# A change to a kernel

A Trainium2 kernel in raw Bass. Each change is traced through the code before it is run; then its result is given, and at the end why.

## The inputs

The reference program's inputs, by name, type and shape:

~~~text
x: float32 [1250, 512]
src: int32 [20000]
dst: int32 [20000]
edge_attr_4: float32 [20000, 4]
edge_attr_8: float32 [20000, 8]
L0_gnn_Wq: float32 [512, 512]
L0_gnn_Wk: float32 [512, 512]
L0_gnn_Wv: float32 [512, 512]
L0_gnn_Wo: float32 [512, 512]
L0_gnn_ln1_g: float32 [512]
L0_gnn_ln1_b: float32 [512]
L0_gnn_ln2_g: float32 [512]
L0_gnn_ln2_b: float32 [512]
L0_gnn_W1: float32 [512, 256]
L0_gnn_b1: float32 [256]
L0_gnn_W2: float32 [256, 512]
L0_gnn_b2: float32 [512]
L0_ffn_gate_w: float32 [8, 512]
L0_ffn_gate_b: float32 [8]
L0_ffn_w1: float32 [8, 512, 2048]
L0_ffn_b1: float32 [8, 2048]
L0_ffn_w2: float32 [8, 2048, 512]
L0_ffn_b2: float32 [8, 512]
L1_gnn_W_up0: float32 [128, 128]
L1_gnn_W_up1: float32 [128, 128]
L1_gnn_W_mlp1: float32 [8, 64]
L1_gnn_W_mlp2: float32 [64, 64]
L1_gnn_W_mlp3: float32 [64, 64]
L1_gnn_W_mlp4: float32 [64, 512]
L1_gnn_W_out0: float32 [256, 128]
L1_gnn_W_out1: float32 [256, 128]
L1_ffn_Wr_sp: float32 [512, 8]
L1_ffn_br_sp: float32 [8]
L1_ffn_Wr_fq: float32 [512, 8]
L1_ffn_br_fq: float32 [8]
L1_ffn_Ws1: float32 [512, 256]
L1_ffn_bs1: float32 [256]
L1_ffn_Ws2: float32 [256, 512]
L1_ffn_bs2: float32 [512]
L1_ffn_W1_sp: float32 [8, 512, 256]
L1_ffn_b1_sp: float32 [8, 256]
L1_ffn_W2_sp: float32 [8, 256, 512]
L1_ffn_b2_sp: float32 [8, 512]
L1_ffn_W1_fq: float32 [8, 512, 256]
L1_ffn_b1_fq: float32 [8, 256]
L1_ffn_W2_fq: float32 [8, 256, 512]
L1_ffn_b2_fq: float32 [8, 512]
~~~

## The kernel

This version passes the check below. Parts that the changes do not touch are left out, as marked.

~~~python
import math
from contextlib import ExitStack
import concourse.bass as bass
from concourse import mybir
F32 = mybir.dt.float32
F16 = mybir.dt.float16
F32R = mybir.dt.float32r
I32 = mybir.dt.int32
U32 = mybir.dt.uint32
ALU = mybir.AluOpType
ACT = mybir.ActivationFunctionType
X_AXIS = mybir.AxisListType.X
NODES, DIM, EDGES = 1250, 512, 20000
P = 125
TILES = NODES // P
KC = DIM // 128
HEADS, DK = 8, 64
LANES, EPP = 128, 2
HALFB, BLOCKS, REGIONS, REGION, CRING = 64, 2 * TILES, 4, 1024, 8
# ... lines 20 to 22 left out
FILLS = 4
# ... lines 24 to 27 left out
ETILES = GROUPS * EPP
# ... lines 29 to 35 left out
EXPERTS = 8
# ... lines 37 to 58 left out
def gnn_moe_gnn_moe(nc, I, out):
# ... lines 60 to 91 left out
    with top:
        sb = tile_in(top)
        X = sb("X", [P, TILES, DIM])
# ... lines 95 to 97 left out
        before = sb("before", [128, 128])
# ... lines 99 to 105 left out
        def front(KT, V):
            with ExitStack() as st:
# ... lines 108 to 146 left out
                with nc.Block() as block:
                    @block.sync
                    def _(sp):
# ... lines 150 to 156 left out
                        part = ETILES // FILLS
                        for f in range(FILLS):
                            sp.dma_start(whole[:, part * f:part * (f + 1), :], fill[:]).then_inc(filled, 16)
# ... lines 160 to 165 left out
                        for i, name in enumerate(("L0_gnn_Wq", "L0_gnn_Wk", "L0_gnn_Wv")):
# ... lines 167 to 174 left out
                    def _(pool):
# ... lines 176 to 196 left out
                        for c in range(ECOLS):
                            for part, (c0, c1) in enumerate(EDGE_PARTS):
                                if c == c0:
                                    pool.wait_ge(pos_ready, part + 1)
# ... lines 201 to 211 left out
                    def _(dve):
# ... lines 213 to 226 left out
                        step(nc.vector.tensor_tensor(oh[:], ge[:, 0:BLOCKS, :], ge[:, 1:BLOCKS + 1, :], ALU.subtract))
# ... lines 228 to 238 left out
                        step(nc.vector.tensor_tensor(start[:], start[:], grp[:], ALU.subtract))
                        step(nc.vector.scalar_tensor_tensor(out=base[:], in0=start[:], scalar=float(GROUP),
                                                            in1=ps[:, TOTALS[0], 0:BLOCKS], op0=ALU.mult, op1=ALU.add))
                        for c0, c1 in EDGE_PARTS:
                            mine, wide = slice(c0, c1), [LANES, BLOCKS, c1 - c0]
                            step(nc.vector.tensor_tensor(tmp[:, :, mine], cum[:, :, mine], base[:].unsqueeze(2).to_broadcast(wide), ALU.add))
                            step(nc.vector.tensor_tensor(tmp[:, :, mine], tmp[:, :, mine], oh[:, :, mine], ALU.mult))
                            step(nc.vector.tensor_reduce(posF[:, mine], tmp[:, :, mine].rearrange("p b c -> p c b"), X_AXIS, ALU.add))
# ... lines 247 to 260 left out
                        step(nc.vector.reciprocal(rstd[:], root[:]))
                        for t in range(TILES):
                            nc.vector.tensor_scalar(X[:, t, :], X[:, t, :], mv[:, t, 0:1], rstd[:, t:t + 1],
                                                    ALU.subtract, ALU.mult).then_inc(applied, 1)
# ... lines 265 to 285 left out
                        for m in range(KC * len(CHUNKS)):
# ... lines 287 to 289 left out
                            for half in range(2):
                                mine, others = slice(DK * half, DK * (half + 1)), slice(DK * (1 - half), DK * (2 - half))
                                last = nc.vector.tensor_tensor(KT[others, 2 * j + half, c0:c0 + cn], ps[mine, n % 8, 0:cn],
                                                               KT[mine, 2 * j + half, c0:c0 + cn].bitcast(F32), ALU.subtract)
                            last.then_inc(moved, 1)
                    @block.tensor
                    def _(pe):
# ... lines 297 to 309 left out
                        for n, (which, j, c0, cn) in enumerate(jobs):
# ... lines 311 to 325 left out
                    def _(act):
# ... lines 327 to 336 left out
                        for n, (which, j, c0, cn) in enumerate(jobs):
# ... lines 338 to 350 left out
        def layer_norm(src, dst, gain=None, shift=None, add_to=None, turned_to=None, chunks=None, pool_work=None):
            with ExitStack() as st:
# ... lines 353 to 361 left out
                with nc.Block() as block:
# ... lines 363 to 372 left out
                    def _(dve):
# ... lines 374 to 381 left out
                        step(nc.vector.reciprocal(rstd[:], root[:]))
                        if gain is None:
                            for t in range(TILES):
                                nc.vector.tensor_scalar(dst[:, t, :], src[:, t, :], mv[:, t, 0:1], rstd[:, t:t + 1],
                                                        ALU.subtract, ALU.mult).then_inc(applied, 1)
                        else:
                            dve.wait_ge(params, 32)
                            for t in range(TILES):
                                step(nc.vector.scalar_tensor_tensor(out=dst[:, t, :], in0=src[:, t, :], scalar=mv[:, t, 0:1],
                                                                    in1=gainB[:], op0=ALU.subtract, op1=ALU.mult))
# ... lines 392 to 424 left out
        def query_tiles(stack):
# ... lines 426 to 436 left out
            def split(pool, i, par):
# ... lines 438 to 443 left out
                nc.gpsimd.tensor_tensor(QS[par][:, 1, :, 0:P], QF[:], QS[par][:, 0, :, 0:P].bitcast(F32),
                                        ALU.subtract).then_inc(upper_ready, 1)
# ... lines 446 to 448 left out
        def count_edges(LA, stage, split):
# ... lines 450 to 452 left out
            with ExitStack() as st:
# ... lines 454 to 471 left out
                with nc.Block() as block:
# ... lines 473 to 492 left out
                    def _(dve):
# ... lines 494 to 496 left out
                        nc.vector.tensor_tensor(local[:].rearrange("p (g t) -> p g t", t=EPP),
                                                RECS[:, :, 1].rearrange("p (g t) -> p g t", t=EPP),
                                                low[:].unsqueeze(2).to_broadcast([128, GROUPS, EPP]), ALU.subtract)
# ... lines 500 to 506 left out
                        def one_hots(g, k):
# ... lines 508 to 511 left out
                            nc.vector.tensor_tensor(ohD[:, EPP * k:EPP * (k + 1), :],
                                                    nodes16[:, 0:2 * HALFB].unsqueeze(1).to_broadcast([128, EPP, 2 * HALFB]),
                                                    key16[:, bass.ds(g, 1), :].rearrange("p a t -> p (a t)")
                                                    .unsqueeze(2).to_broadcast([128, EPP, 2 * HALFB]), ALU.is_equal)
# ... lines 516 to 545 left out
                    def _(act):
                        act.wait_ge(numbered, 1)
                        act.sem_inc(evicted, REGIONS)
                        for b in range(BLOCKS):
# ... lines 550 to 561 left out
                            if b + REGIONS < BLOCKS:
                                act.wait_ge(logged, 2 * (b + 1))
                                nc.scalar.activation(ps[:, first:first + HALFN], zeros[:, 0:1].to_broadcast([128, HALFN]),
                                                     ACT.Copy).then_inc(evicted, 1)
        def attend(KT, V, LA, T, QS, tiles_scored, q_split, stage, split):
            with ExitStack() as st:
# ... lines 568 to 572 left out
                S = sb("S", [P, 2, NODES])
                PT = sb("PT", [P, 4, TILES, P])
                mx, z, rz = sb("mx", [P, 2, HEADS]), sb("z", [P, 2, HEADS]), sb("rz", [P, HEADS])
# ... lines 576 to 587 left out
                with nc.Block() as block:
# ... lines 589 to 601 left out
                    def _(pe):
                        def scores(par, h, pairs):
                            if h == 0:
                                pe.wait_ge(q_split[par], pairs)
                            for c0, cn in CHUNKS:
                                for part in range(2):
                                    last = nc.tensor.matmul(score_ps[:P, c0:c0 + cn], QS[par][:, part, h, 0:P],
                                                            KT[:, h, c0:c0 + cn], start=part == 0, stop=part == 1)
# ... lines 610 to 619 left out
                        def values(par, q, part):
                            for s in range(TILES // 2 * part, TILES // 2 * (part + 1)):
# ... lines 622 to 626 left out
                            if part == 1:
# ... lines 628 to 635 left out
                        def step(r, par, h, earlier, after):
                            i = 2 * r + par
                            n = HEADS * i + h
                            if after >= 2:
                                pe.wait_ge(masked, n + 2)
                                ahead = (HEADS * par + h + 2) // HEADS
                                scores(ahead % 2, (h + 2) % HEADS, r + 1 + ahead // 2)
                            if earlier >= 2:
                                if h % 2 == 0:
                                    pe.wait_ge(copied, 2 * n)
                                if h == 2:
                                    pe.wait_ge(normed, i + 1)
                                values(par if h >= 2 else 1 - par, (h // 2 - 1) % PAIRS, h % 2)
                                if h == 1:
                                    spread_inverse(1 - par, i)
                            if after >= 1:
                                pe.wait_ge(copied, 2 * (n + 1))
                                pe.wait_ge(probs_ready, n + 2)
                                turn((h + 1) % HEADS)
# ... lines 655 to 665 left out
                        for part in range(2):
                            values(1, PAIRS - 1, part)
                        spread_inverse(1, TILES)
                    @block.vector
                    def _(dve):
# ... lines 671 to 673 left out
                        def mask(n, par, h, pairs):
# ... lines 675 to 678 left out
                            nc.vector.tensor_tensor_reduce(
                                out=S[:, h % 2, :], in0=score_ps[:P, 0:NODES], in1=LA[:, 2 * pairs - 2 + par, :],
                                scale=1.0, scalar=-3e38, op0=ALU.add, op1=ALU.max,
                                accum_out=mx[:, par, h:h + 1]).then_inc(masked, 1)
                            dve.wait_ge(masked, n + 1)
                            nc.vector.tensor_scalar(mx[:, par, h:h + 1], mx[:, par, h:h + 1], -1.0, None,
# ... lines 685 to 697 left out
                        def step(r, par, h, earlier, after):
                            i = 2 * r + par
                            n = HEADS * i + h
                            if after >= 2:
                                dve.wait_ge(turned, 2 * (n + 1))
                                ahead = (HEADS * par + h + 2) // HEADS
                                mask(n + 2, ahead % 2, (h + 2) % HEADS, r + 1 + ahead // 2)
                            if h == 1 and earlier >= 2:
                                normalise(i - 1, 1 - par)
                            if after >= 1:
                                if earlier >= 3:
                                    dve.wait_ge(valued, pairs_before(r, par, h))
                                copy(n + 1, h + 1)
                            if h == 3 and i + 1 < TILES:
                                deepen(i + 1)
                            if h == HEADS - 1:
                                dve.wait_ge(probs_ready, n + 1)
                                nc.vector.reciprocal(rz[:], z[:, par, :]).then_inc(inverse, 1)
                                nc.vector.tensor_scalar(has[:], mx[:, par, h:h + 1], 1e20, None, ALU.is_lt).then_inc(inverse, 1)
                                dve.wait_ge(inverse, 3 * i + 2)
                                nc.vector.tensor_scalar(rz_wide[:], rz[:].unsqueeze(2).to_broadcast([P, HEADS, DK]),
                                                        has[:], None, ALU.mult).then_inc(inverse, 1)
# ... lines 720 to 727 left out
                    def _(act):
                        def exp(n, par, h):
                            act.wait_ge(shifted, n + 1)
                            nc.scalar.activation(S[:, h % 2, :], S[:, h % 2, :], ACT.Exp, bias=mx[:, par, h:h + 1],
# ... lines 732 to 742 left out
                        def step(r, par, h, earlier, after):
                            n = 2 * HEADS * r + HEADS * par + h
                            if h == 1 and earlier >= 2:
                                lift(2 * r + par - 1, 1 - par)
                            if after >= 2:
                                ahead = (HEADS * par + h + 2) // HEADS
                                exp(n + 2, ahead % 2, (h + 2) % HEADS)
                            if after >= 1:
                                if earlier >= 3:
                                    act.wait_ge(valued, pairs_before(r, par, h))
                                copy(n + 1, h + 1)
                        exp(0, 0, 0)
                        exp(1, 0, 1)
                        copy(0, 0)
                        two_tiles(0, step, True, False)
                        with act.Fori(1, TILES // 2 - 1) as r:
                            two_tiles(r, step, False, False)
                        two_tiles(TILES // 2 - 1, step, False, True)
# ... lines 761 to 766 stand in the diff
                    "wo_in", "w1_in", "w2_in", "ln1_in", "ln2_in", "b2_in", "small_in", "last_rows_in")
                x_parts = ((0, 2), (2, 5), (5, TILES))
                x_in = sems_in(st)(*[f"x_in{i}" for i in range(len(x_parts))])
                small_turned, small_ready = sems_in(st)("small_turned", "small_ready")
                mixed, stats1, root1, steps, normed1 = sems_in(st)("mixed", "stats1", "root1", "steps", "normed1")
                turned1, moved1, lifted, relued, lowered = sems_in(st)("turned1", "moved1", "lifted", "relued", "lowered")
                stats2, root2, stats3, root3, scaled3 = sems_in(st)("stats2", "root2", "stats3", "root3", "scaled3")
                residual, shifted_x, normed3, turned3, moved3, gated = sems_in(st)(
                    "residual", "shifted_x", "normed3", "turned3", "moved3", "gated")
                summed1, summed2, logits_in, exped = sems_in(st)("summed1", "summed2", "logits_in", "exped")
                Wo, W1, W2 = sb("Wo", [128, KC, DIM]), sb("W1d", [128, KC, 256]), sb("W2d", [128, 2, DIM])
                g1, s1, g2, s2, b2 = (sb(n, [P, DIM]) for n in ("g1", "s1", "g2", "s2", "b2d"))
                braw, Wraw, bT, Wg = sb("braw", [2, 128]), sb("Wraw", [EXPERTS, DIM]), sb("bT", [128, 2]), sb("Wg", [128, KC, EXPERTS])
                biasB = sb("gate_bias", [P, EXPERTS])
                R1, R1b = sb("R1", [P, 2, DIM]), sb("R1b", [P, 2, DIM])
                U, U2 = sb("U", [P, DIM]), sb("U2", [P, DIM])
                R1T, hT, NT = sb("R1T", [128, 2, KC, P]), sb("hTd", [128, 2, 2, P]), sb("NTd", [128, 2, KC, P])
                st6, mv = sb("st6", [P, 3, 6]), sb("mv", [P, 3, 2, 2])
                root, rstd = sb("root", [P, 3, 2]), sb("rstd", [P, 3, 2])
                shift3 = sb("shift3", [P, 2])
                mx, zs, lg = sb("mx", [P, TILES]), sb("zs", [P, TILES]), sb("lg", wide)
                mix_ps, turn_ps, hid_ps = pb("mix_ps", [128, 2, 512]), pb("turn1_ps", [128, 512]), pb("hid_ps", [128, 512])
                y_ps, turn3_ps, gate_ps = pb("y_ps", [128, 512]), pb("turn3_ps", [128, 512]), pb("gate_ps", [128, 512])
                with nc.Block() as block:
                    @block.sync
                    def _(sp):
# ... lines 793 to 797 left out
                        sp.dma_start(biasB[:], row(I["L0_ffn_gate_b"]).broadcast_to([P, EXPERTS])).then_inc(small_in, 16)
# ... lines 799 to 804 left out
                        for i, (t0, t1) in enumerate(x_parts):
                            sp.dma_start(N[0:120, t0:t1, :], whole_x[0:120, t0:t1, :]).then_inc(x_in[i], 16)
                        sync_work(sp)
                    @block.gpsimd
                    def _(pool):
                        pool_work(pool)
                        pool.wait_ge(b2_in, 16)
                        for t in range(TILES):
                            pool.wait_ge(normed1, t + 1)
# ... lines 814 to 819 left out
                            for i, (t0, t1) in enumerate(x_parts):
                                if t == t0:
# ... lines 822 to 824 left out
                    def _(pe):
                        def mix(t):
                            if t == 0:
                                pe.wait_ge(wo_in, 16)
                            if t >= 2:
                                pe.wait_ge(summed1, t - 1)
                            for k in range(KC):
                                last = nc.tensor.matmul(mix_ps[:P, t % 2, :], FT[:, k, P * t:P * (t + 1)], Wo[:, k, :],
                                                        start=k == 0, stop=k == KC - 1)
                            last.then_inc(mixed, 1)
                        def turn1(t):
                            pe.wait_ge(normed1, t + 1)
# ... lines 837 to 855 left out
                                pe.wait_ge(w2_in, 16)
                            pe.wait_ge(relued, 2 * (t + 1))
                            if t >= 1:
                                pe.wait_ge(summed2, t)
                            for m in range(2):
                                last = nc.tensor.matmul(y_ps[:P, :], hT[:, t % 2, m, :], W2[:, m, :], start=m == 0, stop=m == 1)
                            last.then_inc(lowered, 1)
                        def turn3(t):
                            pe.wait_ge(normed3, t + 1)
                            if t >= 1:
                                pe.wait_ge(moved3, t)
                            for k in range(KC):
                                last = nc.tensor.transpose(turn3_ps[:, P * k:P * (k + 1)], N[:, t, 128 * k:128 * (k + 1)],
                                                           ident[:P, :P])
                            last.then_inc(turned3, 1)
                        def gate(t):
                            pe.wait_ge(moved3, t + 1)
                            for k in range(KC):
                                last = nc.tensor.matmul(gate_ps[:P, EXPERTS * t:EXPERTS * (t + 1)], NT[:, t % 2, k, :], Wg[:, k, :],
# ... lines 875 to 880 stand in the diff
                            last = nc.tensor.transpose(hid_ps[:, 256 + EXPERTS * k:256 + EXPERTS * (k + 1)],
                                                       Wraw[:, 128 * k:128 * (k + 1)], ident[:EXPERTS, :EXPERTS])
                        last.then_inc(small_turned, 1)
                        pe.wait_ge(small_ready, 2)
# ... lines 885 to 892 stand in the diff
                                turn3(s - 3)
                            if s <= TILES:
                                lower(s - 1)
                            if 3 <= s < TILES + 3:
                                gate(s - 3)
                    @block.scalar
                    def _(act):
                        def sqrt(which, t, have, done):
                            act.wait_ge(have, t + 1)
                            nc.scalar.activation(root[:, which, t % 2:t % 2 + 1], mv[:, which, t % 2, 1:2], ACT.Sqrt,
                                                 bias=tiny[:P, :]).then_inc(done, 1)
                        def back1(t):
                            act.wait_ge(turned1, t + 1)
                            if t >= 2:
                                act.wait_ge(lifted, t - 1)
                            nc.scalar.activation(R1T[:, t % 2], turn_ps[:, 0:KC * P].rearrange("p (k c) -> p k c", k=KC),
                                                 ACT.Copy).then_inc(moved1, 1)
                        def relu(t):
                            act.wait_ge(lifted, t + 1)
# ... lines 912 to 918 left out
                            nc.scalar.activation(N[:, t, :], X[:, t, :], ACT.Identity, scale=rstd[:, 2, t % 2:t % 2 + 1],
                                                 bias=shift3[:, t % 2:t % 2 + 1]).then_inc(normed3, 1)
                        def back3(t):
                            act.wait_ge(turned3, t + 1)
                            if t >= 2:
                                act.wait_ge(gated, t - 1)
                            nc.scalar.activation(NT[:, t % 2], turn3_ps[:, 0:KC * P].rearrange("p (k c) -> p k c", k=KC),
                                                 ACT.Copy).then_inc(moved3, 1)
                        act.wait_ge(small_turned, 1)
                        nc.scalar.activation(bT[:], hid_ps[:, 0:2], ACT.Copy).then_inc(small_ready, 1)
                        nc.scalar.activation(Wg[:], hid_ps[:, 256:256 + KC * EXPERTS].rearrange("p (k e) -> p k e", k=KC),
                                             ACT.Copy).then_inc(small_ready, 1)
                        act.wait_ge(small_ready, 2)
                        sqrt(0, 0, stats1, root1)
                        for s in range(1, TILES + 4):
                            if s <= TILES:
                                back1(s - 1)
                            if 2 <= s < TILES + 2:
                                sqrt(1, s - 2, stats2, root2)
# ... lines 938 to 951 stand in the diff
                        def moments(which, t, src, done):
                            step(nc.vector.bn_stats(st6[:, which, :], src))
                            nc.vector.bn_aggr(mv[:, which, t % 2, :], st6[:, which, :]).then_inc(done, 1)
                        def inverse(which, t, done):
                            dve.wait_ge(done, t + 1)
# ... lines 957 to 962 stand in the diff
                            inverse(0, t, root1)
                            if t == 0:
                                dve.wait_ge(ln1_in, 32)
                            step(nc.vector.scalar_tensor_tensor(out=U[:], in0=U[:], scalar=mv[:, 0, t % 2, 0:1], in1=g1[:],
                                                                op0=ALU.subtract, op1=ALU.mult))
                            if t >= 2:
                                dve.wait_ge(turned1, t - 1)
                                dve.wait_ge(residual, t - 1)
                            nc.vector.scalar_tensor_tensor(out=R1[:, t % 2, :], in0=U[:], scalar=rstd[:, 0, t % 2:t % 2 + 1],
                                                           in1=s1[:], op0=ALU.mult, op1=ALU.add).then_inc(normed1, 1)
                        def second_sum(t):
                            dve.wait_ge(lowered, t + 1)
                            dve.wait_ge(residual, t + 1)
                            nc.vector.tensor_tensor(U2[:], y_ps[:P, :], R1b[:, t % 2, :], ALU.add).then_inc(summed2, 1)
                            dve.wait_ge(summed2, t + 1)
                            moments(1, t, U2[:], stats2)
                        def second_norm(t):
                            inverse(1, t, root2)
                            if t == 0:
                                dve.wait_ge(ln2_in, 32)
                            step(nc.vector.scalar_tensor_tensor(out=U2[:], in0=U2[:], scalar=mv[:, 1, t % 2, 0:1], in1=g2[:],
                                                                op0=ALU.subtract, op1=ALU.mult))
# ... lines 985 to 987 left out
                            moments(2, t, X[:, t, :], stats3)
                        def third_scale(t):
                            inverse(2, t, root3)
                            if t >= 2:
                                dve.wait_ge(normed3, t - 1)
                            nc.vector.scalar_tensor_tensor(out=shift3[:, t % 2:t % 2 + 1], in0=mv[:, 2, t % 2, 0:1], scalar=-1.0,
                                                           in1=rstd[:, 2, t % 2:t % 2 + 1], op0=ALU.mult, op1=ALU.mult
                                                           ).then_inc(scaled3, 1)
                        first_sum(0)
                        moments(0, 0, U[:], stats1)
                        first_norm(0)
                        for s in range(1, TILES + 2):
                            if s >= 2:
                                second_sum(s - 2)
                                second_norm(s - 2)
                            if s < TILES:
                                first_sum(s)
                            if s >= 2:
                                third_scale(s - 2)
# ... lines 1007 to 1028 stand in the diff
            W1b, W2b, W3b = sb("W1b", [128, 4, 128]), sb("W2b", [128, 128]), sb("W3b", [128, 128])
            blank, loaded = sems_in(stack)("mlp_blank", "mlp_loaded")
            def clear(pool):
                nc.gpsimd.memset(W1b[:], 0.0)
                nc.gpsimd.memset(W2b[:], 0.0)
                nc.gpsimd.memset(W3b[:], 0.0).then_inc(blank, 1)
            def load(sp):
                sp.dma_start(RECS[:], rec_dram.rearrange("(p c) w -> p c w", p=128)).then_inc(loaded, 16)
                sp.wait_ge(blank, 1)
                for tile in range(8):
                    half = tile % 2
                    sp.dma_start(W1b[REC * tile + 8:REC * (tile + 1), tile // 2, EHID * half:EHID * (half + 1)], I["L1_gnn_W_mlp1"]).then_inc(loaded, 16)
                for half in range(2):
                    mine = slice(EHID * half, EHID * (half + 1))
                    sp.dma_start(W2b[mine, mine], I["L1_gnn_W_mlp2"]).then_inc(loaded, 16)
                    sp.dma_start(W3b[mine, mine], I["L1_gnn_W_mlp3"]).then_inc(loaded, 16)
            return (RECS, (W1b, W2b, W3b), loaded, 16 * 13), load, clear
        def edge_layers(stack, inputs, banks):
            RECS, W, loaded, all_loaded = inputs
# ... lines 1048 to 1102 left out
        def place_choices(N, best, bestI, weight, slot_in, slot_out, sync_work, edges):
            with ExitStack() as st:
# ... lines 1105 to 1118 left out
                own = sb("own", [P, TILES, 2])
# ... lines 1120 to 1125 left out
                wide = [P, TILES, EXPERTS]
# ... lines 1127 to 1130 left out
                with nc.Block() as block:
# ... lines 1132 to 1138 left out
                    def _(pool):
                        step = Chain(pool, slot_steps)
                        column = zeros[:SPLIT + EXPERTS, 0:1]
                        nc.gpsimd.tensor_copy(unit[:], column.to_broadcast([SPLIT + EXPERTS, EXPERTS]))
                        nc.gpsimd.tensor_copy(w8T[:], column.to_broadcast([SPLIT + EXPERTS, NODES])).then_inc(zeroed, 1)
                        nc.gpsimd.tensor_copy(ohT[:], column.unsqueeze(2).to_broadcast([SPLIT + EXPERTS, 2, NODES])).then_inc(zeroed, 1)
# ... lines 1145 to 1163 left out
                    def _(dve):
# ... lines 1165 to 1167 left out
                        step(nc.vector.tensor_copy(idxF[:], bestI[:, :, 0:2]))
                        e8 = count[:P, 0:EXPERTS].unsqueeze(1).to_broadcast(wide)
                        for c in range(2):
                            step(nc.vector.tensor_tensor(oh[:, c], e8, idxF[:, :, c:c + 1].to_broadcast(wide), ALU.is_equal))
                        step(nc.vector.tensor_tensor(routed[:], oh[:, 0], oh[:, 1], ALU.add))
                        step(nc.vector.tensor_scalar(routed[:], routed[:], -1.0, None, ALU.add))
                        step(nc.vector.tensor_tensor(w8[:], oh[:, 0], best[:, :, 0:1].to_broadcast(wide), ALU.mult))
                        step(nc.vector.tensor_tensor(tmp[:], oh[:, 1], best[:, :, 1:2].to_broadcast(wide), ALU.mult))
# ... lines 1176 to 1184 left out
                        step(nc.vector.scalar_tensor_tensor(out=base[:], in0=idxF[:], scalar=float(ROWS0), in1=nodeF[:],
                                                            op0=ALU.mult, op1=ALU.subtract))
                        dve.sem_inc(bases_ready, 1)
                        dve.wait_ge(upper_in, 1)
                        nc.vector.tensor_tensor(w8T[SPLIT:SPLIT + EXPERTS, :].rearrange("e (t n) -> e t n", n=P),
                                                ps[:EXPERTS, 0, 0:128 * TILES].rearrange("e (t n) -> e t n", n=128)[:, :, 0:P],
                                                w8T[0:EXPERTS, :].bitcast(F32).rearrange("e (t n) -> e t n", n=P), ALU.subtract
                                                ).then_inc(lower_in, 1)
                        for c, copied in enumerate((first_out, second_out)):
# ... lines 1194 to 1197 left out
                        for c in range(2):
                            step(nc.vector.tensor_tensor(tmp[:], own8, oh[:, c], ALU.mult))
                            step(nc.vector.tensor_reduce(own[:, :, c], tmp[:], X_AXIS, ALU.add))
                        dve.sem_inc(own_ready, 1)
                        for n in range(2 * TILES):
                            t, c = n // 2, n % 2
                            mine = own[:, t, c:c + 1]
# ... lines 1205 to 1215 left out
                        step(nc.vector.tensor_reduce(rank[:], parts[:], X_AXIS, ALU.add))
# ... lines 1217 to 1220 left out
                        step(nc.vector.tensor_tensor(weight[:], best[:, :, 0:2], keep[:], ALU.mult))
# ... lines 1222 to 1467 left out
        def send_rows(stack, picks):
# ... lines 1469 to 1478 left out
            N, NT = sb("Nup", [P, 2, DIM]), sb("NTup", [128, 2, 4, P])
# ... lines 1480 to 1493 left out
            def fetch(pool):
                for n, (t, source, slots, _) in enumerate(jobs):
# ... lines 1496 to 1502 left out
            def on_pe(pe):
# ... lines 1504 to 1511 left out
                def mix(t):
                    pe.wait_ge(moved, t + 1)
                    if t >= 1:
                        pe.wait_ge(rows_out, t)
                    for q in range(4):
                        last = nc.tensor.matmul(up_ps[:P, MUL * q:MUL * (q + 1)], NT[:, t % 2, q, :], W[:, min(q, 1), :],
                                                start=True, stop=True)
                    last.then_inc(mixed, 1)
                pe.wait_ge(wup_in, 32)
                for s in range(TILES + 1):
                    if s >= 1:
                        mix(s - 1)
# ... lines 1524 to 1550 left out
            def on_dve(dve, between):
                step = Chain(dve, steps)
                for n, (t, _, _, weight) in enumerate(jobs):
# ... lines 1554 to 1558 left out
                    if n % per_tile == per_tile - 1:
# ... lines 1560 to 1564 left out
                        step(nc.vector.reciprocal(rstd[:, t:t + 1], root[:, t:t + 1]))
# ... lines 1566 to 1568 left out
        def messages(MSG, picks):
# ... lines 1570 to 1572 left out
            with ExitStack() as st:
# ... lines 1574 to 1601 left out
                with nc.Block() as block:
# ... lines 1603 to 1697 left out
                    def _(dve):
# ... lines 1699 to 1704 left out
                        def mark(batch, par, tiles):
                            wide = [128, tiles, HALFB]
                            dst = local_dst[:, bass.ds(BATCH // EPP * batch, tiles // EPP), :].rearrange("p g t -> p (g t)")
                            nc.vector.tensor_tensor(oh[:, par, 0:tiles], lane[:].unsqueeze(1).to_broadcast(wide),
                                                    dst.unsqueeze(2).to_broadcast(wide), ALU.is_equal).then_inc(one_hots, 1)
# ... lines 1710 to 1712 left out
                        def between(t):
                            if t < (BLOCKS - FIRST) // CLEAR:
                                nc.vector.memset(MSG[:, FIRST + CLEAR * t:FIRST + CLEAR * (t + 1), :], 0.0).then_inc(cleared, 1)
                            elif t == BLOCKS // CLEAR - 1:
# ... lines 1717 to 1719 left out
                                nc.vector.tensor_tensor(local_dst[:, 0:GROUPS], RECS[:, :, 1].rearrange("p (g t) -> p g t", t=EPP),
                                                        low[:].unsqueeze(2).to_broadcast([128, GROUPS, EPP]), ALU.subtract
# ... lines 1722 to 1737 left out
                        def work(g, par, tiles):
                            for t in range(tiles):
# ... lines 1740 to 1746 left out
                                nc.vector.tensor_tensor(pr[:, 0:2, :], w[:, 0:2, :], s[:, 0:1, :].to_broadcast([128, 2, MUL]), ALU.mult)
                                nc.vector.tensor_tensor(pr[:, 2:8, :].rearrange("p (a m) c -> p a m c", a=2),
                                                        w[:, 2:4, :].unsqueeze(2).to_broadcast([128, 2, 3, MUL]),
                                                        s[:, 1:4, :].unsqueeze(1).to_broadcast([128, 2, 3, MUL]), ALU.mult
# ... lines 1751 to 1761 left out
        def tail(MSG, N, top_of, slots, expertI, load_bank, load_biases):
            BOTH = 2 * EXPERTS
            parts = ((0, 4), (4, 8), (8, TILES))
            wide = [P, 2 * TILES, EXPERTS]
            with ExitStack() as st:
# ... lines 1767 to 1771 left out
                normed, turned_n, moved_n, gated, gated_out, logits_done, shifted_x = sems_in(st)(
                    "normed", "rows_turned", "rows_moved", "gated", "gates_out", "logits_done", "x_shifted")
                reversed_ready, logits_in, exped, chosen, totals, slots_ready, experts_ready = sems_in(st)(
                    "reversed_ready", "logits_in", "exped", "chosen", "totals_ready", "slots_ready", "experts_ready")
# ... lines 1776 to 1785 left out
                lg, probs, oh, before_me = sb("lg", wide), sb("probs", wide), sb("oh", wide), sb("before_me", wide)
                mx, zs, first_of = sb("mx", [P, 2 * TILES]), sb("zs", [P, 2 * TILES]), sb("first_of", [P, 2 * TILES])
# ... lines 1788 to 1793 left out
                turn_ps, gate_ps, hid_ps = pb("turn_ps", [128, 512]), pb("gate_ps", [128, 512]), pb("hid_ps", [128, 2, 512])
# ... lines 1795 to 1798 left out
                with nc.Block() as block:
                    @block.sync
                    def _(sp):
# ... lines 1802 to 1804 left out
                        for b, bank in enumerate(BANKS):
                            own = slice(EXPERTS * b, EXPERTS * (b + 1))
                            sp.dma_start(Wg[:, :, own], I["L1_ffn_Wr_" + bank].rearrange("(k p) n -> p k n", p=128)).then_inc(wg_in, 16)
                            sp.dma_start(gbias[own, :], I["L1_ffn_br_" + bank].rearrange("(e n) -> e n", n=1)).then_inc(wg_in, 16)
# ... lines 1809 to 1834 left out
                    def _(pe):
# ... lines 1836 to 1843 left out
                        def mix(t):
                            if t == 0:
                                pe.wait_ge(wout_in, 32)
                            pe.wait_ge(moved_m, 2 * (t + 1))
                            if t >= 2:
                                pe.wait_ge(added, 2 * (t - 1))
                            for q, (chunks, w) in enumerate(pairs):
                                for n, (side, c) in enumerate(chunks):
                                    last = nc.tensor.matmul(mix_ps[:P, t % 2, MUL * q:MUL * (q + 1)], mT[:, t % 2, side, c, :],
                                                            W[:, w + n, :], start=n == 0, stop=n == 1)
                            last.then_inc(mixed, 1)
# ... lines 1855 to 1862 left out
                        def gate(i):
                            t0, t1 = parts[i]
# ... lines 1865 to 1868 left out
                            pe.wait_ge(moved_n, t1)
                            for k in range(KC):
                                last = nc.tensor.matmul(hid_ps[:BOTH, 1, 0:P * (t1 - t0)], Wg[:, k, :], FT[:, k, P * t0:P * t1],
                                                        start=k == 0, stop=k == KC - 1)
                            last.then_inc(gated, 1)
                        def logits(i):
                            t0, t1 = parts[i]
                            pe.wait_ge(gated_out, i + 1)
                            for t in range(t0, t1):
                                last = nc.tensor.transpose(gate_ps[:P, BOTH * t:BOTH * (t + 1)], gT[:, P * (t - t0):P * (t - t0 + 1)],
                                                           ident[:BOTH, :BOTH])
                            last.then_inc(logits_done, 1)
# ... lines 1881 to 1902 left out
                        for s in range(TILES + 5):
# ... lines 1904 to 1908 left out
                            if 1 <= s <= TILES:
                                mix(s - 1)
                            if 2 <= s < TILES + 2:
                                turn_rows(s - 2)
                            for i, (t0, t1) in enumerate(parts):
                                if s == t1 + 2:
                                    gate(i)
                                if s == t1 + 3:
                                    logits(i)
# ... lines 1918 to 1922 left out
                        nc.tensor.matmul(gate_ps[:P, 0:TOTALS], ones[:P, :P], flat, start=True, stop=True).then_inc(totals, 1)
# ... lines 1924 to 1928 left out
                    def _(act):
# ... lines 1930 to 1950 left out
                        def gates_out(i):
                            t0, t1 = parts[i]
                            act.wait_ge(gated, i + 1)
                            if i >= 1:
                                act.wait_ge(logits_done, i)
                            nc.scalar.activation(gT[:, 0:P * (t1 - t0)], hid_ps[:BOTH, 1, 0:P * (t1 - t0)], ACT.Identity,
                                                 bias=gbias[:, 0:1]).then_inc(gated_out, 1)
                        for s in range(TILES + 4):
# ... lines 1959 to 1967 left out
                            for i, (t0, t1) in enumerate(parts):
                                if s == t1 + 3:
                                    gates_out(i)
                        act.wait_ge(logits_in, 1)
                        nc.scalar.activation(probs[:], lg[:], ACT.Exp).then_inc(exped, 1)
                        act.wait_ge(bias_ready, 1)
                        for n, (m, c0, cn) in enumerate(jobs):
# ... lines 1975 to 1978 left out
                    def _(dve):
# ... lines 1980 to 1992 left out
                        def rescale(t):
                            dve.wait_ge(root_done, t + 1)
                            step(nc.vector.reciprocal(rstd[:, t:t + 1], root[:, t:t + 1]))
# ... lines 1996 to 2002 left out
                        def over_experts(ap):
                            return ap.unsqueeze(2).to_broadcast(wide)
                        logit = gate_ps[:P, 0:TOTALS].rearrange("p (n e) -> p n e", e=EXPERTS)
                        dve.wait_ge(logits_done, len(parts))
                        step(nc.vector.tensor_reduce(mx[:], logit, X_AXIS, ALU.max))
                        nc.vector.tensor_tensor(lg[:], logit, over_experts(mx[:]), ALU.subtract).then_inc(logits_in, 1)
                        dve.wait_ge(exped, 1)
                        step(nc.vector.tensor_reduce(zs[:], probs[:], X_AXIS, ALU.add))
                        step(nc.vector.reciprocal(zs[:], zs[:]))
                        step(nc.vector.tensor_tensor(probs[:], probs[:], over_experts(zs[:]), ALU.mult))
                        step(nc.vector.tensor_reduce(top_of[:], probs[:], X_AXIS, ALU.max))
                        step(nc.vector.tensor_tensor(lg[:], probs[:], over_experts(top_of[:]), ALU.is_equal))
                        dve.wait_ge(reversed_ready, 1)
                        lowest = rev[:].unsqueeze(1).to_broadcast(wide)
                        step(nc.vector.tensor_tensor(lg[:], lg[:], lowest, ALU.mult))
                        step(nc.vector.tensor_reduce(first_of[:], lg[:], X_AXIS, ALU.max))
# ... lines 2019 to 2021 left out
                        by_expert = gate_ps[:P, 0:TOTALS].rearrange("p (t e) -> p e t", t=TILES)
# ... lines 2023 to 2025 left out
                        step(nc.vector.tensor_tensor(tiles_before, tiles_before, cum[:], ALU.subtract))
# ... lines 2027 to 2033 left out
                        step(nc.vector.tensor_tensor(start[:], start[:], grp[:], ALU.subtract))
                        step(nc.vector.tensor_scalar(grp[:], start[:], float(LANES), None, ALU.mult))
                        row_start = grp[:].unsqueeze(1).to_broadcast([P, TILES, BOTH])
# ... lines 2037 to 2039 left out
                        step(nc.vector.tensor_reduce(slotF[:], before_me[:], X_AXIS, ALU.add))
                        nc.vector.tensor_copy(slots[:P], slotF[:]).then_inc(slots_ready, 1)
                        for b in range(2):
                            tile_wide = [P, TT1, EXPERTS - 1]
                            last = nc.vector.tensor_tensor(
                                at_least[:, b], count[:P, 0:TT1].unsqueeze(2).to_broadcast(tile_wide),
                                start[:, EXPERTS * b + 1:EXPERTS * (b + 1)].unsqueeze(1).to_broadcast(tile_wide), ALU.is_ge)
                        step(last)
                        step(nc.vector.tensor_reduce(ef[:], at_least[:].rearrange("p b t e -> p (b t) e"), X_AXIS, ALU.add))
# ... lines 2049 to 2085 left out
        def experts1(expertI, first, space, N_rows, slots_of_second, biases, picks, result):
# ... lines 2087 to 2089 left out
            N = 2 * TT1
# ... lines 2091 to 2286 left out
        with ExitStack() as moe:
            sb1 = tile_in(moe)
            best, bestI = sb1("best", [P, TILES, 8]), sb1("bestI", [P, TILES, 8], U32)
            weight = sb1("weight", [P, TILES, 2])
            slot_in, slot_out = sb1("slot_in", [P, TILES, 2], I32), sb1("slot_out", [128, TILES, 2], I32)
            with ExitStack() as first:
                weights_of_first, load_first_weights = first_weights(first)
                with ExitStack() as routing:
                    sb2 = tile_in(routing)
                    N, probs = sb2("N", [P, TILES, DIM]), sb2("probs", [P, TILES, EXPERTS])
                    edges, load_edges, clear_edges = edge_inputs(routing)
                    dense(N, probs, best, bestI, load_edges, clear_edges)
                    place_choices(N, best, bestI, weight, slot_in, slot_out, load_first_weights, edges)
# ... lines 2300 to 2303 left out
            with ExitStack() as ffn:
# ... lines 2305 to 2309 left out
                N = MSG[:P, 0:TILES, :]
                tail(MSG, N, top_of, slots, expertI, load_first_bank, load_first_biases)
                picks = [(yout1[bank], lambda t, b=b: slots[:, 2 * t + b:2 * t + b + 1], lambda t, b=b: top_of[:, 2 * t + b:2 * t + b + 1])
                         for b, bank in enumerate(BANKS)]
# ... lines 2314 to 2335 left out
~~~

## The check

Each version is built for the chip and then run in the instruction-level simulator with its race detector on. The run must end, and the outputs must be finite and agree with the reference within bounds. A version can fail by a data race, a semaphore race, a deadlock, NaN or inf, wrong values, a read of memory that it has not written, or a refusal by the build. The simulator fills memory that was never written with NaN and refuses most reads of bytes that still belong to an earlier tile.

## Change 1, to the kernel above

~~~diff
--- before.py
+++ after.py
@@ -761,6 +761,7 @@
                         lift(TILES - 1, 1)
         def dense(N, probs, best, bestI, sync_work, pool_work):
             wide = [P, TILES, EXPERTS]
+            CHOICE_PARTS = ((0, TILES),)
             with ExitStack() as st:
                 sb, pb = tile_in(st), bank_in(st)
                 wo_in, w1_in, w2_in, ln1_in, ln2_in, b2_in, small_in, last_rows_in = sems_in(st)(
@@ -875,6 +876,7 @@
                                                         start=k == 0, stop=k == KC - 1)
                             last.then_inc(gated, 1)
                         mix(0)
+                        mix(1)
                         pe.wait_ge(small_in, 48)
                         nc.tensor.transpose(hid_ps[:, 0:2], braw[:], ident[:2, :2])
                         for k in range(KC):
@@ -885,8 +887,8 @@
                         for s in range(1, TILES + 4):
                             if s <= TILES:
                                 turn1(s - 1)
-                            if s < TILES:
-                                mix(s)
+                            if s + 1 < TILES:
+                                mix(s + 1)
                             if s <= TILES:
                                 lift(s - 1)
                             if 3 <= s < TILES + 3:
@@ -938,14 +940,15 @@
                                 sqrt(2, s - 2, stats3, root3)
                             if s <= TILES:
                                 relu(s - 1)
+                            if 3 <= s < TILES + 3:
+                                back3(s - 3)
                             if 2 <= s < TILES + 2:
                                 apply3(s - 2)
-                            if 3 <= s < TILES + 3:
-                                back3(s - 3)
                             if s < TILES:
                                 sqrt(0, s, stats1, root1)
-                        act.wait_ge(logits_in, 1)
-                        nc.scalar.activation(probs[:], lg[:], ACT.Exp).then_inc(exped, 1)
+                        for i, (t0, t1) in enumerate(CHOICE_PARTS):
+                            act.wait_ge(logits_in, i + 1)
+                            nc.scalar.activation(probs[:, t0:t1], lg[:, t0:t1], ACT.Exp).then_inc(exped, 1)
                     @block.vector
                     def _(dve):
                         step = Chain(dve, steps)
@@ -957,6 +960,8 @@
                             step(nc.vector.reciprocal(rstd[:, which, t % 2:t % 2 + 1], root[:, which, t % 2:t % 2 + 1]))
                         def first_sum(t):
                             dve.wait_ge(mixed, t + 1)
+                            if t >= 1:
+                                dve.wait_ge(normed1, t)
                             nc.vector.tensor_tensor(U[:], mix_ps[:P, t % 2, :], X[:, t, :], ALU.add).then_inc(summed1, 1)
                             dve.wait_ge(summed1, t + 1)
                         def first_norm(t):
@@ -1007,22 +1012,30 @@
                             if s < TILES:
                                 moments(0, s, U[:], stats1)
                                 first_norm(s)
-                        dve.wait_ge(gated, TILES)
-                        step(nc.vector.tensor_tensor(lg[:], gate_ps[:P, 0:TILES * EXPERTS].rearrange("p (t e) -> p t e", t=TILES),
-                                                     biasB[:].unsqueeze(1).to_broadcast(wide), ALU.add))
-                        step(nc.vector.tensor_reduce(mx[:], lg[:], X_AXIS, ALU.max))
-                        nc.vector.tensor_tensor(lg[:], lg[:], mx[:].unsqueeze(2).to_broadcast(wide),
-                                                ALU.subtract).then_inc(logits_in, 1)
-                        dve.wait_ge(exped, 1)
-                        step(nc.vector.tensor_reduce(zs[:], probs[:], X_AXIS, ALU.add))
-                        step(nc.vector.reciprocal(zs[:], zs[:]))
-                        step(nc.vector.tensor_tensor(probs[:], probs[:], zs[:].unsqueeze(2).to_broadcast(wide), ALU.mult))
-                        for t in range(TILES):
-                            best_of = nc.vector.max(best[:, t, :], probs[:, t, :])
-                        step(best_of)
-                        for t in range(TILES):
-                            index_of = nc.vector.max_index(bestI[:, t, :], best[:, t, :], probs[:, t, :])
-                        step(index_of)
+                        def logits(t0, t1):
+                            own = [P, t1 - t0, EXPERTS]
+                            dve.wait_ge(gated, t1)
+                            step(nc.vector.tensor_tensor(lg[:, t0:t1], gate_ps[:P, EXPERTS * t0:EXPERTS * t1].rearrange("p (t e) -> p t e", e=EXPERTS),
+                                                         biasB[:].unsqueeze(1).to_broadcast(own), ALU.add))
+                            step(nc.vector.tensor_reduce(mx[:, t0:t1], lg[:, t0:t1], X_AXIS, ALU.max))
+                            nc.vector.tensor_tensor(lg[:, t0:t1], lg[:, t0:t1], mx[:, t0:t1].unsqueeze(2).to_broadcast(own),
+                                                    ALU.subtract).then_inc(logits_in, 1)
+                        def choose(i, t0, t1):
+                            own = [P, t1 - t0, EXPERTS]
+                            dve.wait_ge(exped, i + 1)
+                            step(nc.vector.tensor_reduce(zs[:, t0:t1], probs[:, t0:t1], X_AXIS, ALU.add))
+                            step(nc.vector.reciprocal(zs[:, t0:t1], zs[:, t0:t1]))
+                            step(nc.vector.tensor_tensor(probs[:, t0:t1], probs[:, t0:t1], zs[:, t0:t1].unsqueeze(2).to_broadcast(own), ALU.mult))
+                            for t in range(t0, t1):
+                                best_of = nc.vector.max(best[:, t, :], probs[:, t, :])
+                            step(best_of)
+                            for t in range(t0, t1):
+                                index_of = nc.vector.max_index(bestI[:, t, :], best[:, t, :], probs[:, t, :])
+                            step(index_of)
+                        for part in CHOICE_PARTS:
+                            logits(*part)
+                        for i, part in enumerate(CHOICE_PARTS):
+                            choose(i, *part)
         def edge_inputs(stack):
             sb = tile_in(stack)
             RECS = sb("RECS_mlp", [128, ETILES, REC])
~~~

### Trace

1. The diff in order, without judgement.
 - `dense` gains `CHOICE_PARTS = ((0, TILES),)`, one part (0, 10).
 - Tensor queue: `mix(1)` is added after `mix(0)`; in the loop `mix(s)` becomes `mix(s + 1)` under `s + 1 < TILES`. Touches `mix_ps`, `summed1`, `mixed`.
 - Scalar queue: `back3(s - 3)` now precedes `apply3(s - 2)`; touches `turned3`, `moved3`, `normed3`, `NT`, `N`. The final Exp loops over parts.
 - Vector queue: `first_sum(t)` gains `dve.wait_ge(normed1, t)` for t >= 1; touches `U`.
 - Vector queue: the closing softmax and top-k become `logits` and `choose`, on slices of `lg`, `mx`, `zs`, `probs`, `best`, `bestI`.

2. Does the earlier `mix` overwrite a bank still being read? `mix_ps` is [128, 2, 512] fp32, so each index is one 2 KiB bank. `mix(0)` writes bank 0 and `mix(1)` bank 1, neither with an earlier reader in this block. At s=1, `mix(2)` writes bank 0, read by `first_sum(0)`; its wait is `summed1 >= 1`, which that read increments. At s=5, `mix(6)` writes bank 0 after `summed1 >= 5`, i.e. `first_sum(4)` finished. At s=8, `mix(9)` writes bank 1 after `summed1 >= 8`, i.e. `first_sum(7)`. At s=9 the guard 10 < 10 is false. The tiles are 0 to 9, once each, so `mixed` still ends at 10. Meanwhile the reader may be in the other bank, which the Trainium skill's PSUM page lists as clean. `pe.wait_ge(summed1, t - 1)` closes it.

3. `mix(1)` reads `FT` and `Wo`. `Wo` is covered by `pe.wait_ge(wo_in, 16)` in `mix(0)`, earlier on this queue. `FT` is an input of the same kind as for `mix(0)`, with no wait for it inside the printed `mix`, so tile 1 asks nothing new of it within this block.

4. What ordering did the old position of `mix` give the vector engine for free? Formerly `mix(s)` followed `turn1(s-1)`, which waits `normed1 >= s`, so `mixed >= s+1` implied that `first_norm(s-1)` had finished reading `U`. Now `mix(s)` issues in trip s-1 after `turn1(s-2)` only, and `mixed >= s+1` implies merely `normed1 >= s-1`. Could `first_sum(s)` then write `U` while the last operation of `first_norm(s-1)` reads it? At s=1 the new wait is `normed1 >= 1`, at s=9 `normed1 >= 9`, each the increment of that very reader. The lost edge is replaced exactly.

5. Other things that hung on the old edge, buffer by buffer.
 - `R1[:, t % 2]`: `first_norm(t)` has `turned1 >= t-1` and `residual >= t-1` for t >= 2, covering the transpose and the pool's use of tile t-2.
 - `mv[:, 0, t % 2]`: the scalar reader of tile t-2 is `sqrt(0, t-2)`; `inverse(0, t-2)` already waited `root1 >= t-1`.
 - `rstd[:, 0, t % 2]`: its reader in `first_norm(t-2)` finished under `normed1 >= t-1`, waited in `first_sum(t-1)`.
 - `root[:, 0, t % 2]`: `sqrt(0, t)` waits `stats1 >= t+1`, issued after the chained reciprocal of t-2.
 - `shift3`: `third_scale` keeps `normed3 >= t-1`.
 None relied on `mixed` alone.

6. Does the scalar swap break `rstd[:, 2, ...]`? `inverse(2, t)` overwrites the slot of t-2 before `third_scale` reaches its `normed3` wait. It waits `root3 >= t+1`, from `sqrt(2, t)` in scalar trip t+2. `apply3(t-2)` sits in trip t, ahead of it on a queue the Trainium skill's PSUM page calls strict FIFO. The swap inside a trip leaves that unchanged. `NT[:, t % 2]` keeps `gated >= t-1`.

7. Can the swap or the early `mix` close a cycle? Take trip s=5.
 - Tensor: `turn1(4)` needs `normed1 >= 5`, from vector trip 4. `mix(6)` needs `summed1 >= 5`, `first_sum(4)`, also trip 4. `lift(4)` follows `back1(4)`. `turn3(2)` needs `normed3 >= 3`, scalar trip 4, and `moved3 >= 2`, `back3(1)`, scalar trip 4.
 - Scalar: `back3(2)` needs `turned3 >= 3`, which comes from that `turn3(2)`; nothing there needs `apply3(3)`. `relu(4)` comes before it. Then `apply3(3)` follows.
 - Vector: `second_sum(3)` needs `lowered >= 4`, tensor trip 4; `first_sum(5)` needs `mixed >= 6`, issued in tensor trip 4, and `normed1 >= 5`, vector trip 4.
 First trips: `first_sum(1)` needs `mixed >= 2`, from the hoisted `mix(1)`, and `normed1 >= 1`. Last: at s=12 `back3(9)` needs `apply3(9)`, done at s=11; trip s=13 does nothing for tiles. Every dependency points to an earlier trip or an earlier place in the same one. The waits of `lift`, and the opening of `apply3`, are left out; the moves do not alter them.

8. Semaphore counts. `mixed`, `summed1` and `normed1` each have one incrementing queue in the printed lines. `logits_in` is raised once and waited at 1; `exped` likewise. No wait can be met by a different increment.

9. The rewritten ending. `logits(0, 10)` waits `gated >= 10`, the old threshold, before reading `gate_ps[:P, 0:80]` as [125, 10, 8]; `biasB` broadcasts to the same shape. One PSUM input per instruction, as before. `mx[:, 0:10].unsqueeze(2).to_broadcast(own)` gives [125, 10, 8] against `lg[:, 0:10]`. `choose(0, 0, 10)` waits `exped >= 1` before `probs`. The reductions are chained, and the ten `max` calls end in `step(best_of)` before `max_index`. Trailing dimensions omitted from an index also occur in `oh[:, c]` and `R1T[:, t % 2]`. No removed wait lacks a counterpart, and `own` shadows nothing in `dense`.

10. Weighing. The riskiest access is the write of `U` in `first_sum(t)`, whose protection vanished when `mix` moved ahead of `turn1`; `dve.wait_ge(normed1, t)` restores it. Banks, slots, counts and waits all close, with residual doubt only over hidden lines. The forecast is a pass.

Verdict before the run: it passes the check (chance of passing: 92 in 100).

### Result

The version passed the check.

## Why change 1 passed

A near version failed with a data race:

~~~text
RaceCondition: Single-core race (core 0)
WRITE(U) without proper synchronization with prior op READ(U) which is DVE instruction #824, but this WRITE is only synchronized with DVE instructions through #823.
Prior Instruction I-5482 : DVE TensorScalarPtr wait:S[steps_2]>=3 out=[dt.float32@R1_set:[[1024, 125], [1, 512]]] in=[dt.float32@U_set:[[512, 125], [1, 512]], dt.float32@rstd_2_set:[[6, 125], [1, 1]], dt.float32@s1_set:[[512, 125], [1, 512]]] op0=AluOpType.mult reverse0=False op1=AluOpType.add reverse1=False apply_transpose=False is_tensor_scalar_addr=False is_scalar_tensor_tensor=True is_tensor_tensor_scan=False negate_second_output=False  update:S[normed1]++1
[cut]
~~~

From that version to this one:

~~~diff
--- before.py
+++ after.py
@@ -762,5 +762,5 @@
         def dense(N, probs, best, bestI, sync_work, pool_work):
             wide = [P, TILES, EXPERTS]
-            CHOICE_PARTS = ((0, TILES - 1), (TILES - 1, TILES))
+            CHOICE_PARTS = ((0, TILES),)
             with ExitStack() as st:
                 sb, pb = tile_in(st), bank_in(st)
@@ -961,4 +961,6 @@
                         def first_sum(t):
                             dve.wait_ge(mixed, t + 1)
+                            if t >= 1:
+                                dve.wait_ge(normed1, t)
                             nc.vector.tensor_tensor(U[:], mix_ps[:P, t % 2, :], X[:, t, :], ALU.add).then_inc(summed1, 1)
                             dve.wait_ge(summed1, t + 1)
~~~

The easiest place to break is the rewrite of `U` in `first_sum`. `U` has one slot, and the last operation of `first_norm` reads it without joining the `step` chain; it raises only `normed1`.

Before the change, `mix(s)` came after `turn1(s - 1)`, whose `pe.wait_ge(normed1, t + 1)` meant `normed1 >= s`. So `dve.wait_ge(mixed, t + 1)` also covered that reader. With `mix(1)` hoisted and `mix(s + 1)` in the loop, `mixed >= s + 1` guarantees only `normed1 >= s - 1`. The added `dve.wait_ge(normed1, t)` restores the missing edge.

The near version lacks that wait. Its message names the reader: R1 out, `U`, rstd and s1 in, `update:S[normed1]++1`. Its `wait:S[steps_2]>=3` fits t = 0: bn_stats, reciprocal and the first scalar_tensor_tensor make three steps. The unsynchronised write is therefore very likely `first_sum(1)`; synchronisation reached #823, and the reader is #824.

The deciding rule comes from the message: queue order alone does not order a Vector write after an earlier Vector read of the same bytes. The Trainium skill's VectorE page warns of stale data only for a same-engine read-after-write. The near version's effect on a chip is not run.

The trace in hindsight. The forecast was right. Step 4 decided it: it found the lost `mixed` to `normed1` edge, and the line that replaces it; the near version's message names the reader of `U` that this edge guarded. Recounted: `mix(9)` at s=8 waits `summed1 >= 8`; `back3(9)` runs at s=12.

Step 6 leans on strict FIFO, which the PSUM page does not state as an order of completion on the Scalar engine. A firmer edge is printed: `back3(t-2)` in scalar trip t+1 waits `turned3 >= t-1`, and `turn3(t-2)` before it waits `normed3 >= t-1`.

Steps 5 and 7 touch left-out lines: the pool work behind `residual`, the waits of `lift`, and the opening of `apply3`. The pass settles those doubts for the simulator.

To carry over. When a producer is moved earlier on one queue, list what its semaphore used to imply through the waits ahead of it. For each single-slot buffer its consumer overwrites, check that a wait still covers the previous trip's last reader, even on the same Vector queue.
